# A change to a kernel

A Trainium2 kernel in raw Bass. Each change is traced through the code before it is run; then its result is given, and at the end why.

## The inputs

The reference program's inputs, by name, type and shape:

~~~text
x: float32 [4, 192, 128, 128]
L0_conv_temperature: float32 [4, 1, 1]
L0_conv_qkv_w: float32 [576, 192, 1, 1, 1]
L0_conv_qkv_dw_w: float32 [576, 1, 3, 3, 3]
L0_conv_proj_w: float32 [192, 192, 1, 1, 1]
L0_conv_fc_w: float32 [9, 12, 1, 1, 1]
L0_conv_fc_b: float32 [9]
L0_conv_dep_w: float32 [192, 9, 3, 3, 3]
L0_conv_dep_b: float32 [192]
L0_conv_gate_w1: float32 [96, 192, 1, 1]
L0_conv_gate_b1: float32 [96]
L0_conv_gate_w2: float32 [1, 96, 1, 1]
L0_conv_gate_b2: float32 [1]
L1_conv_Wk: float32 [192, 192]
L1_conv_Wv: float32 [192, 192]
L1_conv_Wr: float32 [192, 192]
L1_conv_Wo: float32 [192, 192]
L1_conv_ln_g: float32 [192]
L1_conv_ln_b: float32 [192]
L1_conv_w_decay: float32 [192]
L1_conv_u: float32 [192]
~~~

## The kernel

This version passes the check below. Parts that the changes do not touch are left out, as marked.

~~~python
import concourse.bass as bass
from concourse import mybir
from contextlib import ExitStack
F = mybir.dt.float32
ALU = mybir.AluOpType
ACT = mybir.ActivationFunctionType
AX = mybir.AxisListType
B, C, H, W = 4, 192, 128, 128
HW = H * W
HEADS, CPG = 4, 48
C3 = 3 * C
G3 = 3 * HEADS
GROUPS = 32
CG = C // GROUPS
HALF = C // 2
ROW = C3 * W
# ... lines 17 to 25 left out
class Stage:
# ... lines 27 to 34 left out
    def sb(self, name, shape):
        return self.ctx.enter_context(self.nc.sbuf_tensor(f"{self.name}_{name}", shape, F))
    def ps(self, name, shape):
        return self.ctx.enter_context(self.nc.psum_tensor(f"{self.name}_{name}", shape, F))
    def sem(self, name):
        self.sems.append(self.nc.alloc_semaphore(f"{self.name}_{name}"))
        return self.sems[-1]
    def block(self):
        return self.ctx.enter_context(self.nc.Block())
def group_stats(nc, x, stat0):
    LOAD, BN = 4096, 512
    PER = CG * HW
    NL = PER // LOAD
    xg = x.rearrange("b (g c) h w -> (b g) (c h w)", g=GROUPS)
    with Stage(nc, "gs") as st:
        xt = st.sb("xt", [128, 2, LOAD])
# ... lines 51 to 90 left out
def pointwise(nc, x, stat0, w1t, gate_b1, w2t, gate_b2, u, gate_sums):
    M, NM = 112, 6
    T, SUB = 1024, 512
# ... lines 94 to 96 left out
    with Stage(nc, "pw") as st:
# ... lines 98 to 102 left out
        xt = st.sb("xt", [HALF, 2, 2, T])
# ... lines 104 to 114 left out
        normed, product, by_act, by_dve = map(st.sem, ("normed", "product", "by_act", "by_dve"))
        P, A, D = NM + 1, 4, 5
        RT, RS = T // W, SUB // W
        def rows_back(lo, h, m, q):
            top = RT - 1 - q * RS
            stop = top - RS
            rows = slice(top, stop if stop >= 0 else None, -1)
            return ut[lo:M, h, m, :].rearrange("p (r w) -> p r w", w=W)[:, rows, :]
        block = st.block()
        def load(sp, j, b):
            sp.dma_start(xt[:, b % 2, :, :], xv[b, :, :, bass.ds(j * T, T)]).then_inc(loaded[b % 2], 16)
# ... lines 126 to 135 left out
        def _(sp):
# ... lines 137 to 140 left out
            for b in range(B):
                for k in range(2):
                    g = b * GROUPS + k * (HALF // CG)
                    src = bass.AP(stat0.tensor, 2 * g, [[2, HALF // CG], [0, CG], [1, 2]])
# ... lines 145 to 149 left out
            def turn(j, last):
                for b in range(B):
                    if not (last and b >= 2):
                        sp.wait_ge(normed, 4 * j + b + 1)
                        load(sp, j if b < 2 else j + 1, (b + 2) % B)
                    store(sp, j, b)
# ... lines 156 to 235 left out
def depthwise(nc, u, dww, bands, d):
    GC = 8
    CQK = 2 * C
    NG = CQK // GC
    BL = 256
    CP = CQK // 96
    VC = 64
    NV = C // VC
    VR = 16
    NR = H // 2 // VR
    S = NV * NR
# ... lines 247 to 249 left out
    with Stage(nc, "dw") as st:
# ... lines 251 to 259 left out
        po = [st.ps(f"p{c}", [128, B * W]) for c in range(GC)]
        wl, cleared, placed, bands_stored, zeros_stored, padded = map(
            st.sem, ("wl", "cleared", "placed", "bands_stored", "zeros_stored", "padded"))
# ... lines 263 to 267 left out
        product, by_act, tapped = map(st.sem, ("product", "by_act", "tapped"))
        block = st.block()
        def load(sp, n, h):
            for k in range(4):
                sp.dma_start(it[:, h, k * GC:(k + 1) * GC, 1:W + 1],
                             uv[:, bass.ds(n * (GC * B) + k * GC, GC), :]).then_inc(loaded[h], 16)
            rows = bands[bass.ds(n * (GC * 3), GC * 3), :]
            src = bass.AP(rows.tensor, rows.offset, [[1, H], [BL, GC * 3], [1, H]])
            sp.dma_start(tt[:, h, :, :], src).then_inc(loaded[h], 16)
# ... lines 277 to 283 left out
        def load_v(sp, b, k):
            g, r = divmod(k, NR)
            c0 = CQK + VC * g
            for half in range(2):
                lo = H // 2 * half + VR * r - 1
                first, last = max(lo, 0), min(lo + VR + 2, H)
                part = slice(VC * half, VC * half + VC)
                src = u[c0:c0 + VC, b, first * W:last * W].rearrange("c (h w) -> c h w", w=W)
                sp.dma_start(vi[part, k % 2, first - lo:last - lo, 1:W + 1], src).then_inc(v_loaded[k % 2], 16)
                if last - first < VR + 2:
                    slot = 0 if lo < 0 else VR + 1
                    sp.dma_start(vi[part, k % 2, slot, 1:W + 1],
                                 d[0, 0:VC * W].rearrange("(p w) -> p w", w=W)).then_inc(v_loaded[k % 2], 16)
        def store_v(sp, b, k):
            g, r = divmod(k, NR)
            c0 = CQK + VC * g
# ... lines 300 to 305 left out
        def _(sp):
            sp.dma_start(wsm[:, :, :], dww[0:CQK].rearrange("(p i) a d y x -> p (a i) (d y x)", i=CP)[:, :, 9:18]).then_inc(wl, 16)
# ... lines 308 to 314 left out
            for b in range(B):
                for at in (0, PAD_IMG - ROW):
                    sp.dma_start(d[b, at:at + ROW].rearrange("(p n) -> p n", p=128), zero[:, :]).then_inc(zeros_stored, 16)
# ... lines 318 to 320 left out
            for h in range(2):
                sp.sem_inc(stored[h], 1)
                sp.sem_inc(v_stored[h], 1)
                load_v(sp, 0, h)
                load(sp, h, h)
            def turns(b, last):
                for k in range(S):
                    n, h = S * b + k, k % 2
                    sp.wait_ge(product, GC * (n + 1))
# ... lines 330 to 350 left out
        def _(pe):
            with pe.Fori(0, NG // 2) as i:
                for h in range(2):
                    n = 2 * i + h
                    pe.wait_ge(loaded[h], 80 * i + 80)
                    for c in range(GC):
# ... lines 357 to 362 left out
                        mm.then_inc(product, 1)
        @block.scalar
        def _(act):
            act.sem_inc(by_act, GC)
            with act.Fori(0, NG // 2) as i:
                for h in range(2):
                    n = 2 * i + h
                    act.wait_ge(stored[h], 16 * B * i + 1)
                    for c in range(GC):
                        act.wait_ge(product, GC * n + c + 1)
                        nc.scalar.activation(ot[:, h, c, :], po[c][:, :], ACT.Copy).then_inc(by_act, 1)
        @block.vector
        def _(dve):
            nc.vector.memset(band[:, :, :, :], 0.0).then_inc(cleared, 1)
            nc.vector.memset(zero[:, :], 0.0).then_inc(cleared, 1)
            dve.wait_ge(wl, 16)
            dve.wait_ge(cleared, 1)
            for dy in range(3):
                nc.vector.tensor_copy(band[:, :, :, H - dy:H - dy + 1],
                                      wsm[:, :, 3 * dy:3 * dy + 3].rearrange("p i (x a) -> p i x a", a=1)).then_inc(placed, 1)
            dve.wait_ge(v_weights, 32)
            with dve.Fori(0, B) as b:
                for k in range(S):
                    g, h, n = k // NR, k % 2, S * b + k
                    dve.wait_ge(v_loaded[h], 16 * (v_loads(range(h, S, 2)) * b + v_loads(range(h, k + 1, 2))))
                    dve.wait_ge(v_stored[h], 32 * (S // 2 * b + k // 2) + 1)
                    for tap in range(9):
                        dy, dx = divmod(tap, 3)
                        top = VR + 1 - dy
                        rows = slice(top, top - VR if top >= VR else None, -1)
                        src, w = vi[:, h, rows, dx:dx + W], wv[:, g, tap:tap + 1]
                        if tap == 0:
                            nc.vector.tensor_scalar(vo[:, h], src, w, None, ALU.mult).then_inc(tapped, 1)
                        else:
                            dve.wait_ge(tapped, 9 * n + tap)
                            nc.vector.scalar_tensor_tensor(vo[:, h], src, w, vo[:, h], ALU.mult, ALU.add).then_inc(tapped, 1)
def image(d, b):
    return d[b, ROW:ROW + C3 * HW].rearrange("(c t) -> c t", t=HW)
def gram(nc, d, gram_d):
    QK = 2 * CPG
    with Stage(nc, "gr") as st:
# ... lines 404 to 407 left out
        product, copied, stored = map(st.sem, ("product", "copied", "stored"))
        block = st.block()
        @block.sync
        def _(sp):
            with sp.Fori(0, B) as b:
                for hd in range(HEADS):
                    sp.wait_ge(product, HEADS * b + hd + 1)
                    for k in range(2):
                        img = image(d, b).rearrange("c (h w) -> h c w", h=H)
                        c0 = k * C + hd * CPG
                        for e in range(0, CPG, 12):
                            sp.dma_start(qk[:, hd % 2, k * CPG + e:k * CPG + e + 12, :],
                                         img[:, c0 + e:c0 + e + 12, :]).then_inc(loaded[hd % 2], 16)
# ... lines 421 to 424 left out
        def _(pe):
            pe.sem_inc(product, 2)
            with pe.Fori(0, B) as b:
                for hd in range(HEADS):
                    pe.wait_ge(loaded[hd % 2], 256 * b + 128 * (hd // 2 + 1))
                    pe.wait_ge(copied, HEADS * b + hd + 1)
                    for w in range(W):
                        tok = qk[:, hd % 2, :, w]
                        mm = nc.tensor.matmul(pg[hd % 2][:, :], tok, tok, start=w == 0, stop=w == W - 1)
                    mm.then_inc(product, 1)
        @block.vector
        def _(dve):
            dve.sem_inc(copied, 2)
            with dve.Fori(0, B) as b:
                for hd in range(HEADS):
                    dve.wait_ge(product, HEADS * b + hd + 3)
                    nc.vector.tensor_copy(g[:, bass.ds(HEADS * b + hd, 1), :].rearrange("p a c -> p (a c)"),
                                          pg[hd % 2][:, :]).then_inc(copied, 1)
def attention_scores(nc, gram_d, temperature, attn_d):
    QK, NI = 2 * CPG, B * HEADS
    with Stage(nc, "as") as st:
        g = st.sb("g", [QK, NI, QK])
        gd = st.sb("gd", [QK, NI, QK])
        ident = st.sb("ident", [QK, QK])
        ones = st.sb("ones", [QK, QK])
        nrm = st.sb("nrm", [QK, NI, QK])
        nq = st.sb("nq", [CPG, NI])
        temp = st.sb("temp", [CPG, HEADS])
        a = st.sb("a", [CPG, NI, CPG])
        pd = st.ps("pd", [QK, 3, 512])
        loaded, consts, step, diag, rooted, stored = map(st.sem, ("loaded", "consts", "step", "diag", "rooted", "stored"))
        block = st.block()
        @block.sync
        def _(sp):
            sp.dma_start(g[:, :, :], gram_d).then_inc(loaded, 16)
            sp.dma_start(temp[:, :], bass.AP(temperature.tensor, 0, [[0, CPG], [1, HEADS]])).then_inc(loaded, 16)
            sp.wait_ge(step, 9)
            sp.dma_start(attn_d, a[:, :, :]).then_inc(stored, 16)
            sp.wait_ge(stored, 16)
        @block.gpsimd
        def _(pool):
# ... lines 466 to 468 left out
            nc.gpsimd.affine_select(out=ident[:, :], in_=ident[:, :], compare_op=ALU.not_equal, fill=1.0,
                                    base=0, pattern=[[-1, QK]], channel_multiplier=1).then_inc(consts, 1)
        @block.vector
        def _(dve):
            dve.wait_ge(loaded, 32)
            dve.wait_ge(consts, 3)
            idb = ident[:, :].rearrange("p (a k) -> p a k", a=1).to_broadcast([QK, NI, QK])
            nc.vector.tensor_tensor(gd[:, :, :], g[:, :, :], idb, ALU.mult).then_inc(step, 1)
            dve.wait_ge(step, 1)
            nc.vector.tensor_reduce(nq[:, :], gd[0:CPG, :, :], AX.X, ALU.add).then_inc(step, 1)
            dve.wait_ge(rooted, 2)
            nc.vector.tensor_scalar(nrm[:, :, :], nrm[:, :, :], 1e-12, None, ALU.max).then_inc(step, 1)
            nc.vector.tensor_scalar(nq[:, :], nq[:, :], 1e-12, None, ALU.max).then_inc(step, 1)
            dve.wait_ge(step, 4)
            nc.vector.reciprocal(nrm[0:CPG, :, CPG:QK], nrm[0:CPG, :, CPG:QK]).then_inc(step, 1)
            nc.vector.reciprocal(nq[:, :], nq[:, :]).then_inc(step, 1)
            dve.wait_ge(step, 6)
            nc.vector.tensor_tensor(a[:, :, :], g[0:CPG, :, CPG:QK], nrm[0:CPG, :, CPG:QK], ALU.mult).then_inc(step, 1)
            dve.wait_ge(step, 7)
            nqb = nq[:, :].rearrange("p (n a) -> p n a", a=1).to_broadcast([CPG, NI, CPG])
            nc.vector.tensor_tensor(a[:, :, :], a[:, :, :], nqb, ALU.mult).then_inc(step, 1)
            dve.wait_ge(step, 8)
            for hd in range(HEADS):
                av = a[:, :, :].rearrange("p (b h) k -> p b h k", h=HEADS)[:, :, hd, :]
                last = nc.vector.tensor_scalar(av, av, temp[:, hd:hd + 1], None, ALU.mult)
            last.then_inc(step, 1)
        @block.tensor
        def _(pe):
            pe.wait_ge(step, 1)
            gf = gd[:, :, :].rearrange("p n k -> p (n k)")
            for t in range(3):
                last = nc.tensor.matmul(pd[:, t, :], ones[:, :], gf[:, t * 512:(t + 1) * 512], start=True, stop=True)
            last.then_inc(diag, 1)
        @block.scalar
        def _(act):
            act.wait_ge(diag, 1)
            nc.scalar.activation(nrm[:, :, :].rearrange("p n k -> p (n k)"), pd[:, :, :].rearrange("p a b -> p (a b)"),
# ... lines 506 to 557 stand in the diff
            act.wait_ge(added, NBANK + 2 * CQ * i + CQ * (h + 1))
            for bb in range(2):
                for q in range(CQ):
                    act.dma_start(rows16(t, 2 * h + bb, q, i), xt[:, h, q, bb, :]).then_inc(stored[h], 16)
        @block.sync
        def _(sp):
            sp.wait_ge(consts, 2)
            dv = branch_w.rearrange("c o d y x -> o c (d y x)")
            sp.dma_start(taps[0:9, :, :], dv[:, :, 9:18]).then_inc(wl, 16)
            sp.dma_start(taps[9:10, :, 4:5], branch_b.rearrange("(a c k) -> a c k", a=1, k=1),
# ... lines 568 to 582 stand in the diff
            for h in range(2):
# ... lines 584 to 622 stand in the diff
                load_x(act, 0, h)
            with act.Fori(0, NB - 1) as i:
                for h in range(2):
                    store(act, i, h)
                    act.wait_ge(stored[h], 16 * 2 * CQ * (i + 1))
                    load_x(act, i + 1, h)
            for h in range(2):
# ... lines 630 to 636 stand in the diff
                nc.tensor.matmul(pr[n % 2][:, :], fcx[:, :], taps[:, :, n], start=True, stop=True).then_inc(rprod, 1)
# ... lines 638 to 644 stand in the diff
                            for c4 in range(4):
# ... lines 646 to 692 stand in the diff
    with Stage(nc, "aw") as st:
        a = st.sb("a", [CPG, NI, CPG])
        e = st.sb("e", [CPG, NI, CPG])
        rank = st.sb("rank", [CPG, NI, CPG])
        mx = st.sb("mx", [CPG, NI])
        sm = st.sb("sm", [CPG, NI])
        gsum = st.sb("gsum", [1, NS])
        g1 = st.sb("g1", [1, 1])
        ones = st.sb("ones", [1, CPG])
        kk = st.sb("kk", [CPG, 1])
        pj = st.sb("pj", [CPG, HEADS, C])
        ptt = st.sb("ptt", [CPG, NI, C])
        pk = st.ps("pk", [CPG, 1])
        po = [st.ps(f"p{k}", [CPG, C]) for k in range(2)]
        loaded, step, kb, product, copied, expd, stored = map(
            st.sem, ("loaded", "step", "kb", "product", "copied", "expd", "stored"))
        block = st.block()
        @block.sync
        def _(sp):
            sp.dma_start(a[:, :, :], attn_d).then_inc(loaded, 16)
            sp.dma_start(rank[:, :, :], rank_d).then_inc(loaded, 16)
            sp.dma_start(gsum[:, :], gate_sums).then_inc(loaded, 16)
            sp.dma_start(pj[:, :, :], projt.rearrange("(h c) o -> c h o", h=HEADS)).then_inc(loaded, 16)
            for b in range(B):
                sp.wait_ge(copied, HEADS * (b + 1))
                sp.dma_start(pt_d[b].rearrange("(h c) o -> c h o", h=HEADS), ptt[:, HEADS * b:HEADS * (b + 1), :]).then_inc(stored, 16)
            sp.wait_ge(stored, 16 * B)
        @block.vector
        def _(dve):
            nc.vector.memset(ones[:, :], 1.0)
            dve.wait_ge(loaded, 64)
            nc.vector.tensor_reduce(g1[:, :], gsum[:, :], AX.X, ALU.add).then_inc(step, 1)
            nc.vector.tensor_reduce(mx[:, :], a[:, :, :], AX.X, ALU.max).then_inc(step, 1)
            dve.wait_ge(step, 2)
            nc.vector.tensor_tensor(a[:, :, :], a[:, :, :], mx[:, :].rearrange("p (n a) -> p n a", a=1).to_broadcast([CPG, NI, CPG]),
                                    ALU.subtract).then_inc(step, 1)
            dve.wait_ge(kb, 1)
            nc.vector.tensor_scalar(kk[:, :], pk[:, :], float(CPG) / (B * HW), -1.0, ALU.mult, ALU.add).then_inc(step, 1)
            dve.wait_ge(step, 4)
            nc.vector.tensor_scalar(rank[:, :, :], rank[:, :, :], kk[:, 0:1], None, ALU.is_le).then_inc(step, 1)
            dve.wait_ge(step, 5)
            dve.wait_ge(expd, 1)
            nc.vector.tensor_tensor(e[:, :, :], e[:, :, :], rank[:, :, :], ALU.mult).then_inc(step, 1)
            dve.wait_ge(step, 6)
            nc.vector.tensor_reduce(sm[:, :], e[:, :, :], AX.X, ALU.add).then_inc(step, 1)
# ... lines 738 to 740 left out
            nc.vector.tensor_tensor(e[:, :, :], e[:, :, :], sm[:, :].rearrange("p (n a) -> p n a", a=1).to_broadcast([CPG, NI, CPG]),
                                    ALU.mult).then_inc(step, 1)
            for n in range(NI):
                dve.wait_ge(product, n + 1)
                nc.vector.tensor_copy(ptt[:, n, :], po[n % 2][:, :]).then_inc(copied, 1)
# ... lines 746 to 751 left out
        def _(pe):
# ... lines 753 to 755 left out
            for n in range(NI):
                wait(pe, copied, n - 1)
                nc.tensor.matmul(po[n % 2][:, :], e[:, n, :], pj[:, n % HEADS, :], start=True, stop=True).then_inc(product, 1)
def apply_attention(nc, d, t, pt_d, x1, stat1):
    T, SUB = 1024, 512
    NJ = HW // T
    NS = HW // SUB
    with Stage(nc, "ap") as st:
        pw = st.sb("pw", [HALF, B, 2, C])
# ... lines 765 to 772 left out
        po = [st.ps(f"p{k}", [HALF, SUB]) for k in range(4)]
        pgm = st.ps("pgm", [HALF, B * 4])
# ... lines 775 to 777 left out
        product, added, consts, step, avg, rooted, s_stored, counted = map(
            st.sem, ("product", "added", "consts", "step", "avg", "rooted", "s_stored", "counted"))
# ... lines 780 to 782 left out
        def load(sp, j, b):
            v = image(d, b)[2 * C:3 * C, bass.ds(j * T, T)].rearrange("(k p) t -> p k t", k=2)
            sp.dma_start(vt[:, b % 2, :, :], v).then_inc(loaded[b % 2], 16)
            sp.dma_start(tt[:, b % 2, :, :], tv[b, :, :, bass.ds(j * T, T)]).then_inc(loaded[b % 2], 16)
        @block.sync
        def _(sp):
            for b in range(B):
                sp.dma_start(pw[:, b, :, :], pt_d[b].rearrange("(k p) o -> p k o", k=2)).then_inc(weights, 16)
            for h in range(2):
                sp.sem_inc(stored[h], 1)
            load(sp, 0, 0)
            load(sp, 0, 1)
            def turn(j, last):
                for b in range(B):
                    if not (last and b >= 2):
                        sp.wait_ge(added, 4 * (4 * j + b + 2))
                        own_wait(sp, passed)
                        load(sp, j if b < 2 else j + 1, (b + 2) % B)
                    sp.wait_ge(added, 4 * (4 * j + b + 2))
                    own_wait(sp, passed)
                    sp.dma_start(x1v[b, :, :, bass.ds(j * T, T)], xo[:, b % 2, :, :]).then_inc(stored[b % 2], 16)
# ... lines 804 to 813 left out
        def _(pe):
            pe.wait_ge(weights, 16 * B)
            with pe.Fori(0, NJ) as j:
                for b in range(B):
                    n = 4 * j + b
                    pe.wait_ge(loaded[b % 2], 32 * (2 * j + b // 2 + 1))
                    for q in range(2):
                        for m in range(2):
                            pe.wait_ge(added, 4 * n + 2 * q + m + 1)
# ... lines 823 to 825 left out
                            mm.then_inc(product, 1)
# ... lines 827 to 831 left out
        def _(pool):
            nc.gpsimd.memset(grp[:, :, :], 1.0 / CG).then_inc(consts, 1)
            pool.wait_ge(consts, 1)
            nc.gpsimd.affine_select(out=grp[:, :, :], in_=grp[:, :, :], compare_op=ALU.is_ge, fill=0.0, base=0,
                                    pattern=[[-CG, HALF // CG], [0, CG]], channel_multiplier=1).then_inc(consts, 1)
            pool.wait_ge(consts, 2)
            nc.gpsimd.affine_select(out=grp[:, :, :], in_=grp[:, :, :], compare_op=ALU.is_ge, fill=0.0, base=CG - 1,
                                    pattern=[[CG, HALF // CG], [0, CG]], channel_multiplier=-1).then_inc(consts, 2)
        @block.vector
        def _(dve):
            dve.sem_inc(added, 4)
            with dve.Fori(0, NJ) as j:
                for b in range(B):
# ... lines 845 to 847 left out
                    for q in range(2):
                        for m in range(2):
                            cols = slice(q * SUB, (q + 1) * SUB)
                            dve.wait_ge(product, 4 * n + 2 * q + m + 1)
                            nc.vector.tensor_tensor(xo[:, b % 2, m, cols], po[2 * q + m][:, :], tt[:, b % 2, m, cols],
                                                    ALU.add).then_inc(added, 1)
                    dve.wait_ge(added, 4 * (n + 2))
# ... lines 855 to 867 left out
            nc.vector.tensor_tensor(sq[:, :, 1], sq[:, :, 1], mv[:, :, 1], ALU.add).then_inc(step, 1)
# ... lines 869 to 872 left out
            nc.vector.tensor_tensor(sq[:, :, 0], mv[:, :, 0], mv[:, :, 0], ALU.mult).then_inc(avg, 1)
            dve.wait_ge(avg, 3)
            nc.vector.scalar_tensor_tensor(sq[:, :, 1], mv[:, :, 1], GN_EPS, sq[:, :, 0], ALU.add, ALU.subtract).then_inc(avg, 1)
# ... lines 876 to 878 left out
            nc.vector.scalar_tensor_tensor(ss[:, :, 1], mv[:, :, 0], -1.0, ss[:, :, 0], ALU.mult, ALU.mult).then_inc(step, 1)
# ... lines 880 to 887 left out
def tile_loads(sp, dst, x1, pair, tok, sem):
# ... lines 889 to 891 left out
    sp.dma_start(dst[0:64, 1, :], x1[b0, LO:C, tok]).then_inc(sem, 16)
    sp.dma_start(dst[64:128, 1, :], x1[b1, LO:C, tok]).then_inc(sem, 16)
def tile_column(sp, dst, src, sem, second=None):
    second = src if second is None else second
    sp.dma_start(dst[:, 0, :], src[0:LO]).then_inc(sem, 16)
    sp.dma_start(dst[:, 2, :], second[0:LO]).then_inc(sem, 16)
    sp.dma_start(dst[0:64, 1, :], src[LO:C]).then_inc(sem, 16)
    sp.dma_start(dst[64:128, 1, :], second[LO:C]).then_inc(sem, 16)
# ... lines 900 to 910 left out
    for tile, part in ((0, WA2), (2, WC2)):
# ... lines 912 to 918 left out
def wkv_backward(nc, pair, x1, stat1, wkt, wvt, decay, bonus, k_d, v_d, y_d, mx_d):
    with Stage(nc, f"wb{pair}") as st:
# ... lines 921 to 926 left out
        xt = st.sb("xt", [128, 2, 3, CH])
# ... lines 928 to 945 left out
        cleared, vectors, weights, consts, expd, passed = map(
            st.sem, ("cleared", "vectors", "weights", "consts", "expd", "passed"))
        NV = 16 * 12
# ... lines 949 to 1071 left out
        def _(dve):
# ... lines 1073 to 1094 left out
            def recur(m, h):
# ... lines 1096 to 1114 left out
                for tile in range(3):
                    last = nc.vector.scalar_tensor_tensor(den[:, h, tile, :], bt[:, h, tile, :], eu[:, tile, :],
# ... lines 1117 to 1119 left out
                for tile in range(3):
                    last = nc.vector.scalar_tensor_tensor(num[:, h, tile, :], bv[:, h, tile, :], eu[:, tile, :],
# ... lines 1122 to 1124 left out
def wkv_forward(nc, pair, x1, stat1, wrt, wot, decay, bonus, ln_g, ln_b, k_d, v_d, y_d, mx_d, out):
    with Stage(nc, f"wf{pair}") as st:
# ... lines 1127 to 1139 left out
        xt = st.sb("xt", [128, 2, 3, CH])
# ... lines 1141 to 1166 left out
        pr = st.ps("pr", [128, 3, CH])
        po = st.ps("po", [128, 3, CH])
        pm = st.ps("pm", [128, CH])
        pq = st.ps("pq", [128, CH])
        cleared, ones_made, vectors, weights, consts, expd, folded, means, passed = map(
            st.sem, ("cleared", "ones_made", "vectors", "weights", "consts", "expd", "folded", "means", "passed"))
        x_loaded, k_loaded, v_loaded, y_loaded, r_loaded, stored = (
# ... lines 1174 to 1182 left out
        NV = 16 * (4 * 5 + 1)
# ... lines 1184 to 1227 left out
        def _(pe):
# ... lines 1229 to 1248 left out
            def step(n, h, t):
                if has(n):
                    pe.wait_ge(xh_done, n + 1)
                    wait(pe, er_done, n)
                    project(nc, pr, wr, xh[:, h]).then_inc(r_done, 1)
                if has(n, 2):
# ... lines 1255 to 1261 left out
                    project(nc, po, wo, hh[:, h]).then_inc(o_done, 1)
            steps(pe, step)
        @block.scalar
        def _(act):
# ... lines 1266 to 1272 left out
            def step(n, h, t):
                g = 1 - h
                if has(n, 1):
                    act.wait_ge(r_done, n)
                    wait(act, h_done, n - 2)
                    nc.scalar.activation(flat(sg[:, g]), flat(pr[:, :, :]), ACT.Exp, scale=-1.0).then_inc(er_done, 1)
                if has(n):
                    act.wait_ge(x_loaded[h], 64 * (t + 1))
# ... lines 1281 to 1293 left out
                if has(n, 4):
# ... lines 1295 to 1297 left out
                    for dst, src in ((out[b0, 0:LO, tok], xr[:, h, 0, :]), (out[b1, 0:LO, tok], xr[:, h, 2, :]),
                                     (out[b0, LO:C, tok], xr[0:64, h, 1, :]), (out[b1, LO:C, tok], xr[64:128, h, 1, :])):
                        act.dma_start(dst, src).then_inc(stored[h], 16)
# ... lines 1301 to 1330 left out
        def _(pool):
# ... lines 1332 to 1335 left out
            for k in range(2):
                pool.wait_ge(ones_made, k + 1)
                nc.gpsimd.memset(oneb[64 * k:64 * k + 64, 64 * k:64 * k + 64], 1.0 / C).then_inc(ones_made, 1)
            def step(n, h, t):
                g = 1 - h
                if has(n):
# ... lines 1342 to 1344 left out
                    nc.gpsimd.tensor_tensor(flat(bv[:, h]), flat(bt[:, h]), flat(vs[:, h]), ALU.mult).then_inc(bv_done, 1)
                if has(n, 1):
                    pool.wait_ge(rc_done, n)
                    pool.wait_ge(num_done, n)
                    nc.gpsimd.tensor_tensor(flat(num[:, g]), flat(num[:, g]), flat(rc[:, :, :]), ALU.mult).then_inc(yf_done, 1)
                    pool.wait_ge(yf_done, n)
                    pool.wait_ge(y_loaded[g], 16 * (t + h))
                    nc.gpsimd.tensor_tensor(flat(num[:, g]), flat(num[:, g]), flat(yb[:, g]), ALU.add).then_inc(hs_done, 1)
            steps(pool, step)
        @block.vector
        def _(dve):
# ... lines 1356 to 1362 left out
            for at, n, tile in ((WA1, LO, 0), (WB1, 64, 0), (WA2, LO, 1), (WC2, LO, 1), (WB2, LO, 1)):
                nc.vector.tensor_scalar(wo[:, at:at + n], wo[:, at:at + n], lg[:, tile, :], None, ALU.mult).then_inc(folded, 1)
# ... lines 1365 to 1371 left out
            def step(n, h, t):
                g = 1 - h
                if has(n):
                    m = mx[:, bass.ds(n, 1), :].rearrange("p a t -> p (a t)")
# ... lines 1376 to 1379 left out
                    nc.vector.tensor_scalar(negs[:, h, :], s[:, h, :], -1.0, None, ALU.mult)
# ... lines 1381 to 1386 left out
                if has(n, 1):
                    dve.wait_ge(q_done, n)
                    wait(dve, ln_done, n - 1)
                    for tile in range(3):
                        last = nc.vector.scalar_tensor_tensor(den[:, tile, :], bt[:, g, tile, :], eu[:, tile, :],
                                                              qq[:, g, tile, 0:CH], ALU.mult, ALU.add)
# ... lines 1393 to 1398 left out
                if has(n, 1):
# ... lines 1400 to 1402 left out
                    for tile in range(3):
                        last = nc.vector.scalar_tensor_tensor(num[:, g, tile, :], bv[:, g, tile, :], eu[:, tile, :],
                                                              pp[:, g, tile, 0:CH], ALU.mult, ALU.add)
                    last.then_inc(num_done, 1)
                if has(n, 2):
# ... lines 1408 to 1410 left out
                    nc.vector.tensor_tensor(flat(hh[:, h]), flat(num[:, h]), flat(sg[:, h]), ALU.mult).then_inc(h_done, 1)
                if has(n, 3):
                    finish(n - 3, g, t)
            def carry(m, h):
# ... lines 1415 to 1419 left out
                else:
                    dve.wait_ge(scanned, m)
                    nc.vector.tensor_tensor(qq[:, h, :, 0], qq[:, g, :, CH], fac[:, h, :], ALU.mult)
                    nc.vector.tensor_tensor(pp[:, h, :, 0], pp[:, g, :, CH], fac[:, h, :], ALU.mult).then_inc(carried, 1)
                dve.wait_ge(carried, m + 1)
                dve.wait_ge(b_done, m + 1)
            def scans(h, sums, term):
                for tile in range(3):
                    last = nc.vector.tensor_tensor_scan(sums[:, h, tile, 1:CH + 1], ew[:, tile, :].to_broadcast([128, CH]),
                                                        term[:, h, tile, :], sums[:, h, tile, 0:1], ALU.mult, ALU.add)
                return last
            def finish(m, h, t):
                dve.wait_ge(rs_done, m + 1)
                dve.wait_ge(o_done, m + 1)
                nc.vector.tensor_tensor(ot[:, 0, :], po[:, 0, :], ra[:, :], ALU.mult)
                nc.vector.tensor_tensor(ot[:, 2, :], po[:, 2, :], rb[:, :], ALU.mult)
                nc.vector.tensor_tensor(ot[0:64, 1, :], po[0:64, 1, :], ra[0:64, :], ALU.mult)
                nc.vector.tensor_tensor(ot[64:128, 1, :], po[64:128, 1, :], rb[64:128, :], ALU.mult).then_inc(ot_done, 1)
                dve.wait_ge(ot_done, m + 1)
                dve.wait_ge(r_loaded[h], 64 * (t - 1 if h == 1 else t))
                for tile in range(3):
                    last = nc.vector.scalar_tensor_tensor(xr[:, h, tile, :], ot[:, tile, :], cb[:, tile % 2:tile % 2 + 1],
                                                          xr[:, h, tile, :], ALU.add, ALU.add)
                last.then_inc(out_done, 1)
            steps(dve, step)
def build(nc, io, out):
    def scratch(name, shape):
        return nc.dram_tensor(name, shape, F).ap()
    stat0 = scratch("stat0", (B * GROUPS, 2))
    u = scratch("u", (C3, B, HW))
    gate_sums = scratch("gate_sums", (1, B * HW // 512))
    bands = scratch("bands", (2 * C * 3, 256))
    d = scratch("d", (B, PAD_IMG))
# ... lines 1453 to 1459 stand in the diff
    stat1 = scratch("stat1", (B, C, 2))
    k_d = scratch("k_d", (NCH, 128, 3 * CH))
    v_d = scratch("v_d", (NCH, 128, 3 * CH))
    y_d = scratch("y_d", (NCH, 128, 3 * CH))
    mx_d = scratch("mx_d", (128, NCH, 3))
    x = io["x"]
    group_stats(nc, x, stat0)
    pointwise(nc, x, stat0, io["w1t"], io["gate_b1"], io["gate_w2t"], io["gate_b2"], u, gate_sums)
# ... lines 1468 to 1474 stand in the diff
    for pair in range(B // 2):
        wkv_backward(nc, pair, x1, stat1, io["wkt"], io["wvt"], io["w_decay"], io["u"], k_d, v_d, y_d, mx_d)
        wkv_forward(nc, pair, x1, stat1, io["wrt"], io["wot"], io["w_decay"], io["u"], io["ln_g"], io["ln_b"],
                    k_d, v_d, y_d, mx_d, o)
def kernel(**inputs):
    import numpy as np
    import concourse.bacc as bacc
    from concourse.bass_utils import run_bass_kernel_spmd
    def f(name):
        return np.asarray(inputs[name])
    qkv_w = f("L0_conv_qkv_w").reshape(C3, C)
    gate_w1 = f("L0_conv_gate_w1").reshape(HALF, C)
    fc_w = f("L0_conv_fc_w").reshape(9, G3)
    arrays = {
        "x": f("x"),
        "w1t": np.concatenate([gate_w1.T, qkv_w.T], axis=1),
        "gate_b1": f("L0_conv_gate_b1"),
        "gate_w2t": f("L0_conv_gate_w2").reshape(1, HALF).T,
        "gate_b2": f("L0_conv_gate_b2"),
        "qkv_dw_w": f("L0_conv_qkv_dw_w"),
        "temperature": f("L0_conv_temperature"),
        "projt": f("L0_conv_proj_w").reshape(C, C).T,
        "fcb": np.concatenate([fc_w, f("L0_conv_fc_b").reshape(9, 1)], axis=1),
        "branch_w": f("L0_conv_dep_w"),
        "branch_b": f("L0_conv_dep_b"),
        "wkt": f("L1_conv_Wk").T,
        "wvt": f("L1_conv_Wv").T,
# ... lines 1502 to 1509 left out
    maps, io = {}, {}
    for name, a in arrays.items():
        a = np.ascontiguousarray(a)
        maps[f"in_{name}"] = a
        io[name] = nc.dram_tensor(f"in_{name}", a.shape, mybir.dt.from_np(a.dtype), kind="ExternalInput").ap()
    out = nc.dram_tensor("out", (B, C, H, W), F, kind="ExternalOutput").ap()
    build(nc, io, out)
    return run_bass_kernel_spmd(nc, [maps], core_ids=[0]).results[0]["out"]
~~~

## The check

Each version is built for the chip and then run in the instruction-level simulator with its race detector on. The run must end, and the outputs must be finite and agree with the reference within bounds. A version can fail by a data race, a semaphore race, a deadlock, NaN or inf, wrong values, a read of memory that it has not written, or a refusal by the build. The simulator fills memory that was never written with NaN and refuses most reads of bytes that still belong to an earlier tile.

## Change 1, to the kernel above

~~~diff
--- before.py
+++ after.py
@@ -506,52 +506,58 @@
                                  ACT.Sqrt).then_inc(rooted, 1)
             act.wait_ge(step, 2)
             nc.scalar.activation(nq[:, :], nq[:, :], ACT.Sqrt).then_inc(rooted, 1)
-def branch_conv(nc, x, d, fcb, branch_w, branch_b, flags, attn_d, rank_d, t):
+def branch_conv(nc, x, d, fcb, branch_w, branch_b, attn_d, rank_d, t):
     RIN, ROUT = 10, 8
-    KZ = RIN * G3
-    K = KZ + 3
+    Q, S = 30, 32
+    FLAG, TOP, LOW = Q, Q + 1, S + Q
     NB = H // ROUT
     NI = B * HEADS
     JJ = C // CPG
     CQ = CPG // 4
-    zv = d.rearrange("b (r w g c) -> b r g w c", w=W, g=G3, c=CPG)
+    NBANK = 6
+    NW = W // S
+    PIX = G3 * CPG
+    RJ = 6
     with Stage(nc, "bc") as st:
-        taps = st.sb("taps", [10, C, 9])
         fcr = st.sb("fcr", [10, G3 + 1])
-        fcx = st.sb("fcx", [10, K])
-        mask = st.sb("mask", [K, 3, ROUT])
-        wc = st.sb("wc", [K, CPG, 3, JJ, ROUT])
-        tmp = st.sb("tmp", [K, CPG, JJ, ROUT])
-        z = st.sb("z", [K, 2, 2, W + 2, CPG])
-        flag = z[0:3 * NB, 0, 0, :, :]
+        ext = st.sb("ext", [10, 4, G3])
+        fcx = st.sb("fcx", [10, 128])
+        mask = st.sb("mask", [128, 3, ROUT])
+        wc = st.sb("wc", [128, CPG, 3, JJ, ROUT])
+        xp = st.sb("xp", [128, 2, NW, S, CPG])
+        z = st.sb("z", [128, 2, CPG, 2, W + 2])
+        taps = z[0:10, 0, 0:7, :, :].rearrange("p c b w -> p (c b w)")[:, 0:9 * C].rearrange("p (c k) -> p c k", k=9)
+        tmp = z[:, 1, 0:6, :, :].rearrange("p c b w -> p (c b w)")[:, 0:C * ROUT].rearrange("p (c j r) -> p c j r", j=JJ, r=ROUT)
         xt = st.sb("xt", [128, 2, CQ, 2, W])
         a = st.sb("a", [CPG, NI, CPG])
         tri = st.sb("tri", [CPG, CPG, CPG])
-        gt = st.sb("gt", [CPG, CPG, CPG])
-        eq = st.sb("eq", [CPG, CPG, CPG])
+        gt = st.sb("gt", [CPG, RJ, CPG])
+        eq = st.sb("eq", [CPG, RJ, CPG])
         rank = st.sb("rank", [CPG, NI, CPG])
-        pr = [st.ps(f"r{k}", [K, C]) for k in range(2)]
-        NBANK = 6
+        pr = [st.ps(f"r{k}", [128, C]) for k in range(2)]
         po = [st.ps(f"p{k}", [128, 2, W]) for k in range(NBANK)]
-        wl, consts, spread, rprod, rmade, flags_stored, al, ranked, rank_stored = map(
-            st.sem, ("wl", "consts", "spread", "rprod", "rmade", "flags_stored", "al", "ranked", "rank_stored"))
-        z_loaded = [st.sem(f"z_loaded{h}") for h in range(2)]
+        wl, consts, spread, rprod, rmade, al, ranked, rank_stored, flagged = map(
+            st.sem, ("wl", "consts", "spread", "rprod", "rmade", "al", "ranked", "rank_stored", "flagged"))
+        p_loaded = [st.sem(f"p_loaded{h}") for h in range(2)]
         x_loaded = [st.sem(f"x_loaded{h}") for h in range(2)]
         stored = [st.sem(f"stored{h}") for h in range(2)]
-        product, added, cmp = map(st.sem, ("product", "added", "cmp"))
+        product, added, turned, cmp = map(st.sem, ("product", "added", "turned", "cmp"))
         block = st.block()
-        NZ = 2 * RIN + 2
-        def load(sp, i, h):
-            for bb in range(2):
-                b = 2 * h + bb
-                for r in range(RIN):
-                    sp.dma_start(z[r * G3:(r + 1) * G3, h, bb, 1:W + 1, :],
-                                 zv[b, bass.ds(ROUT * i + r, 1)].rearrange("a g w c -> (a g) w c")).then_inc(z_loaded[h], 16)
-                sp.dma_start(z[KZ:K, h, bb, :, :], flags[bass.ds(3 * i, 3)]).then_inc(z_loaded[h], 16)
-        def load_x(sp, i, h):
+        NL = 12
+        def load(sp, i, b):
+            for q in range(4):
+                lo = Q * q
+                for r in range(lo // G3, (lo + Q - 1) // G3 + 1):
+                    first, last = max(lo, r * G3), min(lo + Q, (r + 1) * G3)
+                    row = d[b, bass.ds((ROUT * i + r) * ROW, ROW)].rearrange("(k w n) -> w k n", k=NW, w=S)
+                    c0 = (first - r * G3) * CPG
+                    n = last - first
+                    sp.dma_start(xp[S * q:S * q + S, b % 2, :, first - lo:last - lo, :].rearrange("p k s c -> p k (s c)"),
+                                 row[:, :, c0:c0 + n * CPG]).then_inc(p_loaded[b % 2], 16)
+        def load_x(act, i, h):
             for bb in range(2):
                 for q in range(CQ):
-                    sp.dma_start(xt[:, h, q, bb, :], rows16(x, 2 * h + bb, q, i)).then_inc(x_loaded[h], 16)
+                    act.dma_start(xt[:, h, q, bb, :], rows16(x, 2 * h + bb, q, i)).then_inc(x_loaded[h], 16)
         def rows16(ten, b, q, i):
             return ten[b, 16 * q:16 * q + 16, bass.ds(ROUT * i, ROUT), :]
         def store(act, i, h):
@@ -568,15 +574,15 @@
                          allow_slow_non_contiguous=True).then_inc(wl, 16)
             sp.dma_start(fcr[0:9, :], fcb).then_inc(wl, 16)
             sp.dma_start(a[:, :, :], attn_d).then_inc(al, 16)
-            sp.wait_ge(consts, 6)
-            sp.dma_start(flags, flag).then_inc(flags_stored, 16)
-            sp.wait_ge(flags_stored, 16)
             for h in range(2):
                 load(sp, 0, h)
+            for b in range(2):
+                sp.wait_ge(turned, b + 1)
+                load(sp, 0, b + 2)
             with sp.Fori(0, NB - 1) as i:
-                for h in range(2):
-                    sp.wait_ge(product, 2 * CQ * i + CQ * (h + 1))
-                    load(sp, i + 1, h)
+                for b in range(B):
+                    sp.wait_ge(turned, B * i + b + 3)
+                    load(sp, i + 1, b)
             sp.wait_ge(ranked, NI)
             sp.dma_start(rank_d, rank[:, :, :]).then_inc(rank_stored, 16)
             sp.wait_ge(rank_stored, 16)
@@ -584,39 +590,40 @@
                 sp.wait_ge(stored[h], 16 * 2 * CQ * NB)
         @block.gpsimd
         def _(pool):
-            nc.gpsimd.memset(taps[:, :, :], 0.0).then_inc(consts, 1)
+            nc.gpsimd.memset(taps, 0.0).then_inc(consts, 1)
             nc.gpsimd.memset(fcr[:, 0:G3], 0.0)
             nc.gpsimd.memset(fcr[:, G3:G3 + 1], 1.0).then_inc(consts, 1)
             nc.gpsimd.memset(mask[:, :, :], 1.0)
-            nc.gpsimd.memset(z[:, :, :, 0:1, :], 0.0)
-            nc.gpsimd.memset(z[:, :, :, W + 1:W + 2, :], 0.0)
             nc.gpsimd.memset(tri[:, :, :], 1.0)
-            nc.gpsimd.memset(flag[:, 1:W + 1, :], 1.0).then_inc(consts, 1)
+            nc.gpsimd.memset(xp[:, :, :, Q:S, :], 0.0).then_inc(consts, 1)
             pool.wait_ge(consts, 3)
-            inner = flag[:, 1:W + 1, :]
-            nc.gpsimd.affine_select(out=inner, in_=inner, compare_op=ALU.not_equal, fill=0.0, base=-1,
-                                    pattern=[[0, W], [0, CPG]], channel_multiplier=1).then_inc(consts, 1)
+            nc.gpsimd.memset(xp[0:S, :, :, Q:Q + 1, :], 1.0).then_inc(consts, 1)
             pool.wait_ge(consts, 4)
-            nc.gpsimd.affine_select(out=inner, in_=inner, compare_op=ALU.not_equal, fill=0.0, base=-(3 * NB - 1),
-                                    pattern=[[0, W], [0, CPG]], channel_multiplier=1).then_inc(consts, 1)
+            nc.gpsimd.memset(xp[S:2 * S, :, :, Q:Q + 1, :], 1.0).then_inc(consts, 1)
+            pool.wait_ge(consts, 5)
             nc.gpsimd.affine_select(out=tri[:, :, :], in_=tri[:, :, :], compare_op=ALU.is_gt, fill=0.0, base=0,
                                     pattern=[[1, CPG], [-1, CPG]], channel_multiplier=0).then_inc(consts, 1)
             pool.wait_ge(consts, 6)
-            pat = [[-G3, 3], [-G3, ROUT]]
-            nc.gpsimd.affine_select(out=mask[:, :, :], in_=mask[:, :, :], compare_op=ALU.is_ge, fill=0.0, base=0,
-                                    pattern=pat, channel_multiplier=1).then_inc(consts, 1)
-            pool.wait_ge(consts, 7)
-            nc.gpsimd.affine_select(out=mask[:, :, :], in_=mask[:, :, :], compare_op=ALU.is_ge, fill=0.0, base=G3 - 1,
-                                    pattern=[[G3, 3], [G3, ROUT]], channel_multiplier=-1).then_inc(consts, 1)
-            pool.wait_ge(consts, 8)
-            nc.gpsimd.affine_select(out=mask[:, :, :], in_=mask[:, :, :], compare_op=ALU.not_equal, fill=1.0, base=-KZ,
+            for q in range(4):
+                part = mask[S * q:S * q + S, :, :]
+                nc.gpsimd.affine_select(out=part, in_=part, compare_op=ALU.is_ge, fill=0.0, base=Q * q,
+                                        pattern=[[-G3, 3], [-G3, ROUT]], channel_multiplier=1).then_inc(consts, 1)
+                pool.wait_ge(consts, 7 + 3 * q)
+                nc.gpsimd.affine_select(out=part, in_=part, compare_op=ALU.is_ge, fill=0.0, base=G3 - 1 - Q * q,
+                                        pattern=[[G3, 3], [G3, ROUT]], channel_multiplier=-1).then_inc(consts, 1)
+                pool.wait_ge(consts, 8 + 3 * q)
+                nc.gpsimd.affine_select(out=part, in_=part, compare_op=ALU.is_ge, fill=0.0, base=Q - 1,
+                                        pattern=[[0, 3], [0, ROUT]], channel_multiplier=-1).then_inc(consts, 1)
+                pool.wait_ge(consts, 9 + 3 * q)
+            nc.gpsimd.affine_select(out=mask[:, :, :], in_=mask[:, :, :], compare_op=ALU.not_equal, fill=1.0, base=-FLAG,
                                     pattern=[[0, 3], [0, ROUT]], channel_multiplier=1).then_inc(consts, 1)
-            pool.wait_ge(consts, 9)
-            for n, (row, dy, rout, fill) in enumerate(((0, 0, 0, 0.0), (0, 2, ROUT - 1, 0.0), (1, 0, 0, 1.0), (2, 2, ROUT - 1, 1.0))):
+            pool.wait_ge(consts, 19)
+            for n, (row, dy, rout, fill) in enumerate(((FLAG, 0, 0, 0.0), (FLAG, 2, ROUT - 1, 0.0),
+                                                       (TOP, 0, 0, 1.0), (LOW, 2, ROUT - 1, 1.0))):
                 nc.gpsimd.affine_select(out=mask[:, :, :], in_=mask[:, :, :], compare_op=ALU.not_equal, fill=fill,
-                                        base=-(KZ + row) - 1000 * dy - 10000 * rout,
+                                        base=-row - 1000 * dy - 10000 * rout,
                                         pattern=[[1000, 3], [10000, ROUT]], channel_multiplier=1).then_inc(consts, 1)
-                pool.wait_ge(consts, 10 + n)
+                pool.wait_ge(consts, 20 + n)
         @block.scalar
         def _(act):
             for h in range(2):
@@ -630,7 +637,7 @@
                 store(act, NB - 1, h)
         @block.tensor
         def _(pe):
-            pe.wait_ge(spread, 2)
+            pe.wait_ge(spread, 6)
             pe.wait_ge(wl, 48)
             for n in range(9):
                 wait(pe, rmade, 2 * (n - 1))
@@ -638,7 +645,7 @@
             pe.wait_ge(rmade, 19)
             with pe.Fori(0, NB) as i:
                 for h in range(2):
-                    pe.wait_ge(z_loaded[h], 16 * NZ * (i + 1))
+                    pe.wait_ge(turned, B * i + 2 * h + 2)
                     for q in range(CQ):
                         pe.wait_ge(added, 2 * CQ * i + CQ * h + q + 1)
                         for dx in range(3):
@@ -646,47 +653,89 @@
                                 c = 4 * q + c4
                                 mm = nc.tensor.matmul(po[q % NBANK][32 * c4:32 * c4 + 32, :, :],
                                                       wc[:, c, dx, :, :].rearrange("p j r -> p (j r)"),
-                                                      z[:, h, :, dx:dx + W, c], start=dx == 0, stop=dx == 2,
+                                                      z[:, h, c, :, dx:dx + W], start=dx == 0, stop=dx == 2,
                                                       skip_group_check=True)
                         mm.then_inc(product, 1)
         @block.vector
         def _(dve):
             dve.wait_ge(wl, 48)
-            nc.vector.tensor_copy(fcx[:, 0:KZ].rearrange("p (r g) -> p r g", g=G3),
-                                  fcr[:, 0:G3].rearrange("p (a g) -> p a g", a=1).to_broadcast([10, RIN, G3])).then_inc(spread, 1)
-            nc.vector.tensor_copy(fcx[:, KZ:K], fcr[:, G3:G3 + 1].to_broadcast([10, 3])).then_inc(spread, 1)
-            dve.wait_ge(consts, 13)
+            nc.vector.memset(fcx[:, :], 0.0).then_inc(spread, 1)
+            nc.vector.tensor_copy(ext[:, :, :], fcr[:, 0:G3].rearrange("p (a g) -> p a g", a=1).to_broadcast([10, 4, G3])).then_inc(spread, 1)
+            dve.wait_ge(spread, 2)
+            for q in range(4):
+                at = Q * q % G3
+                last = nc.vector.tensor_copy(fcx[:, S * q:S * q + Q], ext[:, :, :].rearrange("p a g -> p (a g)")[:, at:at + Q])
+            last.then_inc(spread, 1)
+            for p, n in ((FLAG, 2), (LOW, 1)):
+                last = nc.vector.tensor_copy(fcx[:, p:p + n], fcr[:, G3:G3 + 1].to_broadcast([10, n]))
+            last.then_inc(spread, 3)
+            dve.wait_ge(consts, 23)
             nc.vector.memset(wc[:, :, :, :, :], 0.0).then_inc(rmade, 1)
             for n in range(9):
                 dy, dx = divmod(n, 3)
                 dve.wait_ge(rprod, n + 1)
                 dve.wait_ge(rmade, 2 * n + 1)
-                src = pr[n % 2][:, :].rearrange("p (c j a) -> p c j a", j=JJ, a=1).to_broadcast([K, CPG, JJ, ROUT])
-                m = mask[:, dy, :].rearrange("p (a b r) -> p a b r", a=1, b=1).to_broadcast([K, CPG, JJ, ROUT])
-                nc.vector.tensor_tensor(tmp[:, :, :, :], src, m, ALU.mult).then_inc(rmade, 1)
+                src = pr[n % 2][:, :].rearrange("p (c j a) -> p c j a", j=JJ, a=1).to_broadcast([128, CPG, JJ, ROUT])
+                m = mask[:, dy, :].rearrange("p (a b r) -> p a b r", a=1, b=1).to_broadcast([128, CPG, JJ, ROUT])
+                nc.vector.tensor_tensor(tmp, src, m, ALU.mult).then_inc(rmade, 1)
                 dve.wait_ge(rmade, 2 * n + 2)
-                nc.vector.tensor_tensor(wc[:, :, dx, :, :], wc[:, :, dx, :, :], tmp[:, :, :, :], ALU.add).then_inc(rmade, 1)
+                nc.vector.tensor_tensor(wc[:, :, dx, :, :], wc[:, :, dx, :, :], tmp, ALU.add).then_inc(rmade, 1)
+            dve.wait_ge(rmade, 19)
+            nc.vector.memset(z[:, :, :, :, 0:1], 0.0)
+            nc.vector.memset(z[:, :, :, :, W + 1:W + 2], 0.0)
             dve.wait_ge(al, 16)
             dve.sem_inc(added, NBANK)
-            dve.wait_ge(rmade, 19)
-            with dve.Fori(0, NB) as i:
+            def turn(i, h):
+                for b in (2 * h, 2 * h + 1):
+                    dve.wait_ge(p_loaded[b % 2], 16 * NL * (2 * i + b // 2 + 1))
+                    for k in range(NW):
+                        last = nc.vector.transpose(z[:, h, :, b % 2, 1 + S * k:1 + S * k + S],
+                                                   xp[:, b % 2, k, :, :].rearrange("p s c -> p c s"))
+                    last.then_inc(turned, 1)
+            def add(i, h):
+                dve.wait_ge(x_loaded[h], 16 * 2 * CQ * (i + 1))
+                for q in range(CQ):
+                    dve.wait_ge(product, 2 * CQ * i + CQ * h + q + 1)
+                    nc.vector.tensor_tensor(xt[:, h, q, :, :], po[q % NBANK][:, :, :], xt[:, h, q, :, :],
+                                            ALU.add).then_inc(added, 1)
+            def flags(rows, value):
+                for k in range(2):
+                    last = nc.vector.memset(xp[rows, k, :, Q + 1 if rows.start == 0 else Q:S if rows.start == 0 else Q + 1, :], value)
+                return last
+            def order(i):
+                for j0 in range(0, CPG, RJ):
+                    ai = a[:, bass.ds(i, 1), :].to_broadcast([CPG, RJ, CPG])
+                    aj = a[:, bass.ds(i, 1), j0:j0 + RJ].rearrange("p a j -> p j a").to_broadcast([CPG, RJ, CPG])
+                    n = 4 * (CPG // RJ) * i + 4 * (j0 // RJ)
+                    nc.vector.tensor_tensor(gt[:, :, :], ai, aj, ALU.is_gt).then_inc(cmp, 1)
+                    nc.vector.tensor_tensor(eq[:, :, :], ai, aj, ALU.is_equal).then_inc(cmp, 1)
+                    dve.wait_ge(cmp, n + 2)
+                    nc.vector.tensor_tensor(eq[:, :, :], eq[:, :, :], tri[:, j0:j0 + RJ, :], ALU.mult).then_inc(cmp, 1)
+                    dve.wait_ge(cmp, n + 3)
+                    nc.vector.tensor_tensor(gt[:, :, :], gt[:, :, :], eq[:, :, :], ALU.add).then_inc(cmp, 1)
+                    dve.wait_ge(cmp, n + 4)
+                    last = nc.vector.tensor_reduce(rank[:, bass.ds(i, 1), j0:j0 + RJ].rearrange("p a j -> p (a j)"), gt[:, :, :],
+                                                   AX.X, ALU.add)
+                last.then_inc(ranked, 1)
+            turn(0, 0)
+            turn(0, 1)
+            dve.wait_ge(turned, B)
+            flags(slice(0, S), 1.0).then_inc(flagged, 1)
+            dve.wait_ge(flagged, 1)
+            def body(i):
                 for h in range(2):
-                    dve.wait_ge(x_loaded[h], 16 * 2 * CQ * (i + 1))
-                    for q in range(CQ):
-                        dve.wait_ge(product, 2 * CQ * i + CQ * h + q + 1)
-                        nc.vector.tensor_tensor(xt[:, h, q, :, :], po[q % NBANK][:, :, :], xt[:, h, q, :, :],
-                                                ALU.add).then_inc(added, 1)
-                ai = a[:, bass.ds(i, 1), :].to_broadcast([CPG, CPG, CPG])
-                aj = a[:, bass.ds(i, 1), :].rearrange("p a j -> p j a").to_broadcast([CPG, CPG, CPG])
-                nc.vector.tensor_tensor(gt[:, :, :], ai, aj, ALU.is_gt).then_inc(cmp, 1)
-                nc.vector.tensor_tensor(eq[:, :, :], ai, aj, ALU.is_equal).then_inc(cmp, 1)
-                dve.wait_ge(cmp, 4 * i + 2)
-                nc.vector.tensor_tensor(eq[:, :, :], eq[:, :, :], tri[:, :, :], ALU.mult).then_inc(cmp, 1)
-                dve.wait_ge(cmp, 4 * i + 3)
-                nc.vector.tensor_tensor(gt[:, :, :], gt[:, :, :], eq[:, :, :], ALU.add).then_inc(cmp, 1)
-                dve.wait_ge(cmp, 4 * i + 4)
-                nc.vector.tensor_reduce(rank[:, bass.ds(i, 1), :].rearrange("p a j -> p (a j)"), gt[:, :, :],
-                                        AX.X, ALU.add).then_inc(ranked, 1)
+                    add(i, h)
+                    turn(i + 1, h)
+                order(i)
+            with dve.Fori(0, NB - 2) as i:
+                body(i)
+            dve.wait_ge(turned, B * (NB - 1))
+            flags(slice(S, 2 * S), 0.0).then_inc(flagged, 1)
+            dve.wait_ge(flagged, 2)
+            body(NB - 2)
+            for h in range(2):
+                add(NB - 1, h)
+            order(NB - 1)
 def attention_weights(nc, attn_d, rank_d, gate_sums, projt, pt_d):
     NI = B * HEADS
     NS = gate_sums.shape[1]
@@ -1453,7 +1502,6 @@
     gram_d = scratch("gram_d", (2 * CPG, B * HEADS, 2 * CPG))
     attn_d = scratch("attn_d", (CPG, B * HEADS, CPG))
     rank_d = scratch("rank_d", (CPG, B * HEADS, CPG))
-    flags = scratch("flags", (48, W + 2, CPG))
     t = scratch("t", (B, C, H, W))
     pt_d = scratch("pt_d", (B, C, C))
     x1 = scratch("x1", (B, C, HW))
@@ -1468,7 +1516,7 @@
     depthwise(nc, u, io["qkv_dw_w"], bands, d)
     gram(nc, d, gram_d)
     attention_scores(nc, gram_d, io["temperature"], attn_d)
-    branch_conv(nc, x, d, io["fcb"], io["branch_w"], io["branch_b"], flags, attn_d, rank_d, t)
+    branch_conv(nc, x, d, io["fcb"], io["branch_w"], io["branch_b"], attn_d, rank_d, t)
     attention_weights(nc, attn_d, rank_d, gate_sums, io["projt"], pt_d)
     apply_attention(nc, d, t, pt_d, x1, stat1)
     o = out.rearrange("b c h w -> b c (h w)")
~~~

### Trace

**Step 1. Hunks.**
- Signature: `flags` goes; Q=30, S=32, FLAG=30, TOP=31, LOW=62, RJ=6.
- Buffers: `ext`, `xp` are new; `z` becomes `[128, 2, CPG, 2, W + 2]`; `taps` and `tmp` become views of `z`; `gt`/`eq` shrink.
- Semaphores: `p_loaded`, `turned`, `flagged` replace `z_loaded`, `flags_stored`.
- SP: 12 loads per image into `xp`, gated by `turned`.
- Pool: memsets of `xp`, mask by quadrants, `consts` up to 23.
- PE: waits on `spread` 6 and `turned`; new `z` index.
- DVE: `fcx` assembly, transposes, flag rewrites, ranks in eight blocks, peeled loop.
- `build`: scratch and argument removed.

**Step 2. Does it fit?** Bytes per partition: fcr 52, ext 192, fcx 512, mask 96, wc 48·3·4·8·4 = 18432, xp 2·4·32·48·4 = 49152, z 2·48·2·130·4 = 99840, xt 24576, a 3072, tri 9216, gt and eq 1152 each, rank 3072. The sum is 210516. The Trainium skill's SBUF page gives about 208 KiB usable, about 212,800 bytes, so about 2,300 remain. PSUM tensors keep their number: `pr` 768 bytes, `po` 1024 bytes, eight in all, each under a bank.

**Step 3. Do the views stay inside `z`?** `taps` takes 7·260 = 1820 elements and uses 1728. `tmp` takes 1560 and uses 1536. They lie in h=0 and h=1, so they do not overlap. Overwriting comes later: DVE passes `rprod` 9 and `dve.wait_ge(rmade, 19)` before the edge memsets and transposes, so PE's tap reads and the last `tmp` read are finished.

**Step 4. `fcx`.** The memset gives spread 1, `ext` gives 2, then a wait. Offsets `Q * q % G3` are 0, 6, 0, 6; the largest end is 36 of 48. Columns 32q..32q+29 are filled, then 30, 31 and 62 with the bias column. Spread goes to 3, then 6. PE's wait on 6 can only be met by the final increment. Columns 63, 94, 95, 126, 127 stay zero.

**Step 5. `consts` and mask.** Taps 1, fcr 2, xp 3, ones at 4 and 5, tri 6. Quadrants: q=0 gives 7, 8, 9; q=3 gives 16, 17, 18. The FLAG fill gives 19 and the four edits 20 to 23, which is what DVE waits for. With a partition counted from the slice's start, 30q+p−12dy−12rout in 0..11 selects input row dy+rout, and Q−1−p zeroes the two spare partitions. That matches the base values; the code prints no other sliced `affine_select` with which to confirm the origin, but every base is consistent with it. FLAG is one except at (0,0) and (2,7), TOP carries (0,0), LOW carries (2,7). The old three flag rows meant the same.

**Step 6. Loads.** q=0 takes rows 0,1,2; q=1 rows 2,3,4; q=2 rows 5,6,7; q=3 rows 7,8,9: 12 DMAs, so NL=12 is right. The row view `(k w n) -> w k n` has n=576, the old g·c order, and pixel 32k+w. The last row is 10-row window i=15, 120+9=129, within 130 padded rows. Each in-flight slot has its own semaphore: for parity 0, b=0 waits 192(2i+1), b=2 waits 192(2i+2), and the second is issued only after `turned` shows that the first was consumed.

**Step 7. SP against DVE.** Initially b=0,1 load; turned 1 and 2 release b=2,3. In the loop at i=0, turned 3 is the turn of b=2, freeing slot 0 for image (1,0). b=2 waits for 5, the turn of (1,0). At i=14, b=3 waits for 62 of 64. No cycle: turn (i+1, b=0) needs a load released at 4i+3, already reached in the previous turn.

**Step 8. Transposes.** Input `[128, 48, 32]` with steps 1 and 48, output `[128, 48, 32]` with steps 260 and 1. The skill's Vector page says that DVE transposes 32×32 blocks. Per channel, partition 32q+w and column s become partition 32q+s and pixel w. Both operands are fp32 in SBUF at partition 0. Spare s=30,31 entries were set by Pool before `consts` 23, so nothing unwritten arrives in `z`. The Pool memset of s≥30 and the DMA of s<30 can run together but name different bytes.

**Step 9. Flags over time.** Tile 0 has TOP 0, LOW 1. After turned 4, s=31 in partitions 0:32 becomes 1, awaited by `flagged` 1. The dynamic loop covers i=0..13 and turns tiles 1..14. Turned is then 60 = B·15, LOW becomes 0, and body(14) turns tile 15. Each border tile gets its own flag.

**Step 10. PE against DVE on `z` and `po`.** PE waits 4i+2 and 4i+4; those are exactly the two turns of h. add(i,h) waits for product 24i+12h+12 before turn(i+1,h) rewrites z[h]. At i=7, h=1: product 192, then turned 36 follows. `added` starts at 6, so the sixth-bank reuse waits for the matching add. PE's h=1 input was made one body earlier, so add(i,1) is not starved. The unsignalled edge memsets precede `turned` on the same DVE queue, which is the pattern of `ones` in `attention_weights`.

**Step 11. Ranks.** Each block makes four `cmp` increments, 32 per i; n=32i+4·block, waits n+2, n+3, n+4 agree. `ranked` rises once per order, to 16. Does the next block's `tensor_tensor(gt...)` clash with the previous `tensor_reduce` reading `gt`? No wait stands between them. It is a write after a read on one in-order engine. The skill's Vector page says that a following op waits for the pipeline to empty, and its warning concerns reading after writing. Formerly other adds and `product` waits stood between the two. The order rests on the queue alone, so this remains the place where a strict detector could object. Read-after-write pairs in the block are all waited for. `eq` is rewritten only after cmp n+4.

**Step 12. Remaining places.** ACT's loads and stores keep their counts; the rename to `act` inside `load_x` changes nothing. Flag memsets start at partitions 0 and 32. SP's final wait for `ranked` 16 is reachable after order(15). Weights at zero columns meet zero data.

**Step 13. Weighing.** Layout, counts, peeled trips and space all agree. The riskiest new access is the transposes' overwrite of `z[h]`, closed by `dve.wait_ge(product, ...)` in `add`. The remaining doubts are the adjacent `gt` write after read and the narrow space margin. The forecast is a pass.

Verdict before the run: it passes the check (chance of passing: 70 in 100).

### Result

The version failed with a data race.

~~~text
RaceCondition: Single-core race (core 0)
WRITE(bc_gt) without proper synchronization with prior op READ(bc_gt) which is DVE instruction #1393, but this WRITE is only synchronized with DVE instructions through #1392.
Prior Instruction I-6048 : DVE TensorReduce out=[dt.float32@bc_rank_set:R[DVE_tmp_6049][[768, 48], [1, 6]]] in=[dt.float32@bc_gt_set:[[288, 48], [48, 6], [1, 48]]] op=AluOpType.add axis=AxisListType.X 
Current Instruction I-6051 : DVE TensorTensor out=[dt.float32@bc_gt_set:[[288, 48], [1, 288]]] in=[dt.float32@bc_a_set:R[DVE_tmp_6032][[768, 48], [0, 6], [1, 48]], dt.float32@bc_a_set:R[DVE_tmp_6056][[768, 48], [1, 6], [0, 48]]] op=AluOpType.is_gt  update:S[bc_cmp]++1
~~~

## Trying a fix

Step 11 found it: WRITE(bc_gt) I-6051 opens the next block while READ(bc_gt), #1393, is unsignalled; the wait for `n + 4` covers only #1392. `RJ` blocks set it off. Each reduce must count in `ranked` and be awaited, and SP's total must follow.

~~~diff
--- before.py
+++ after.py
@@ -584,5 +584,5 @@
                     sp.wait_ge(turned, B * i + b + 3)
                     load(sp, i + 1, b)
-            sp.wait_ge(ranked, NI)
+            sp.wait_ge(ranked, NI * (CPG // RJ))
             sp.dma_start(rank_d, rank[:, :, :]).then_inc(rank_stored, 16)
             sp.wait_ge(rank_stored, 16)
@@ -715,7 +715,7 @@
                     nc.vector.tensor_tensor(gt[:, :, :], gt[:, :, :], eq[:, :, :], ALU.add).then_inc(cmp, 1)
                     dve.wait_ge(cmp, n + 4)
-                    last = nc.vector.tensor_reduce(rank[:, bass.ds(i, 1), j0:j0 + RJ].rearrange("p a j -> p (a j)"), gt[:, :, :],
-                                                   AX.X, ALU.add)
-                last.then_inc(ranked, 1)
+                    nc.vector.tensor_reduce(rank[:, bass.ds(i, 1), j0:j0 + RJ].rearrange("p a j -> p (a j)"), gt[:, :, :],
+                                            AX.X, ALU.add).then_inc(ranked, 1)
+                    dve.wait_ge(ranked, (CPG // RJ) * i + j0 // RJ + 1)
             turn(0, 0)
             turn(0, 1)
~~~

Every reduce now raises `ranked` and DVE waits for it before the next write of `gt`, within an order and across bodies. The count rises by 8 per order, to 128 after 16, which is SP's new total; `cmp` stays at 32 per order. No space changes. The run stopped in the first order, so the later flag rewrite, the peeled tail and the values remain unproved, but their recount agrees. Chance of passing: 86 in 100.

The patched version passed the check.

The run confirms that the named race is gone and that the later turns, the peeled tail and the values pass; the patched version was not run on a chip. The patch cures the fault with a completion wait. At each order's end it orders more than needed: "be awaited" is required only of the first seven reduces of an order. "covers only #1392" should read through #1392; "`RJ` blocks" means eight blocks of `RJ` rows.

## Why change 1 failed

The rule comes from the message: to the detector, program order on DVE does not order a write behind an earlier read; a wait that covers the reader, or an explicit drain, must. Before the change that cover came through PE: the seventh add after a reduce waits for a `product` count that PE reaches only after the first of those adds, which is queued behind the reduce.

Harm on a chip is not settled. The Vector page's measured stale cases are reads after writes. It draws DRAIN after the last input is consumed, yet says that an instruction not held starts earlier. Step 11 cited only the first of these two statements.

The trace in hindsight. Step 11 wrote "No wait stands between them", and then let "one in-order engine" carry the pair; step 13 kept it as a "remaining doubt" beside a forecast of a pass, and wrongly ranked the transposes' overwrite of `z[h]` as the riskiest new access. The assumption left unchecked was that the detector accepts queue order for a write after a read.

The printed code pointed the other way. The `product` waits that step 11 recalls were the ordering itself, and cutting the work into eight adjacent blocks left none of them between the blocks of one `order` call. Between calls they remain, through the same adds, so the patched version's wait after the eighth block is not needed for `gt`.

Step 10's ground for the unsignalled edge memsets holds: the later `turned` increment on the same DVE queue, which PE awaits, orders PE's reads behind them. The recounted numbers hold: 210516 bytes, 62 at i=14, 192 and 36 at i=7, and `cmp` 32 per `order`.

To carry over. When one DVE computation is split into back-to-back blocks that reuse a scratch tile, check that the last reader of each block, or a later compute instruction on its queue, has an increment and that the next block's first write waits for it, directly or through another engine, or that an explicit drain stands between; the detector does not take DVE queue order for that.
